# A change to a kernel

A Trainium2 kernel in raw Bass. Each change is traced through the code before it is run; then its result is given, and at the end why.

## The inputs

From the reference program:

~~~python
kernel_name = 'mk_lm_tower_d1_tok_ids1024_r4_0a50e3'
~~~

The reference program's inputs, by name, type and shape:

~~~text
x: int32 [4, 512]
L0_tok_e: float32 [8000, 256]
L0_attn_Wq: float32 [256, 256]
L0_attn_Wk: float32 [256, 256]
L0_attn_Wv: float32 [256, 256]
L0_ffn_W_r: float32 [256, 256]
L0_ffn_W_k: float32 [256, 256]
L0_ffn_W_v: float32 [256, 256]
L0_ffn_mu_r: float32 [256]
L0_ffn_mu_k: float32 [256]
~~~

## The kernel

This version passes the check below. Parts that the changes do not touch are left out, as marked.

~~~python
import concourse.bass as bass
from concourse import mybir
from contextlib import ExitStack
F32 = mybir.dt.float32
BF16 = mybir.dt.bfloat16
I32 = mybir.dt.int32
ALU = mybir.AluOpType
ACT = mybir.ActivationFunctionType
AX = mybir.AxisListType
B, T, C = 4, 512, 256
H, D = 16, 16
P = 128
NT = T // P
NC = C // P
GH = 4
NG = H // GH
NH = H // NC
VW = 32
LEAD = 6
SCALE = 1.0 / float(C) ** 0.5
EPS = 1e-5
Q_SLOTS = (0, 0, 0, 1, 1, 2)
K_SLOTS = (0, 1, 2, 0, 1, 0)
NS = len(Q_SLOTS)
KS = NS * D
NM = 3
WQ, WK, WV, WR, WF, WO = range(6)
TASKS = {
    (0, 1): ("oT", 2, -1), (2, 0): ("xT", 0, 1), (2, 1): ("mT", 1, 0), (3, 0): ("xT", 1, 1), (3, 1): ("qk", 0, 1),
    (4, 0): ("qk", 1, 1), (4, 1): ("oT", 3, -1), (5, 0): ("qk", 2, 1), (5, 1): ("qk", 3, 1), (6, 0): ("v", 0, 1),
    (6, 1): ("mT", 2, 0), (7, 0): ("v", 1, 1), (8, 1): ("oT", 0, 0), (9, 0): ("yT", 0, -1), (9, 1): ("yT", 1, -1),
    (10, 1): ("mT", 3, 0), (11, 0): ("fk", 0, -1), (12, 0): ("fk", 1, -1), (12, 1): ("oT", 1, 0),
    (13, 0): ("fr", 0, -1), (13, 1): ("fr", 1, -1), (14, 0): ("fv", 0, -1), (14, 1): ("mT", 0, 1),
    (15, 0): ("fv", 1, -1),
}
WEIGHT_TASKS = {(11, 0): ("w", WR, 1), (12, 0): ("w", WF, 1), (13, 0): ("w", WO, 1)}
PER_BATCH = {"oT": NG, "mT": NG, "xT": NC, "qk": 2 * NC, "v": NT // 2, "yT": NC, "fk": NC, "fr": NT // 2,
             "fv": NT // 2}
def build(nc, ids, e, wq, wk, wv, wr, wf, wo, mu, out):
    ctx = ExitStack()
    with ctx:
        def sb(name, shape, dt=F32):
            return ctx.enter_context(nc.sbuf_tensor(name, shape, dt))
        def pb(name, shape, dt=F32):
            return ctx.enter_context(nc.psum_tensor(name, shape, dt))
        def sem(name):
            return ctx.enter_context(nc.semaphore(name))
# ... lines 48 to 52 left out
        h_all = sb("h_all", [P, B * NT, C])
# ... lines 54 to 56 left out
        rest = sb("rest", [P, 2, T])
        pvT = sb("pvT", [P, T])
        attn = sb("attn", [P, NT, C])
        h2 = sb("h2", [P, NT, C])
        yn = sb("yn", [P, NT, C])
        ynT = sb("ynT", [P, NC, T + 1])
        dT = sb("dT", [P, NC, T])
        xrT = sb("xrT", [P, NC, T])
        xkT = sb("xkT", [P, NC, T])
        kaT = sb("kaT", [P, NC, T])
# ... lines 67 to 88 left out
        mT = sb("mT", [NM * GH * NT, P], BF16)
# ... lines 90 to 93 left out
        ps_bg = pb("ps_bg", [P, T])
# ... lines 95 to 99 left out
        w_psum, w_ready = sem("w_psum"), sem("w_ready")
# ... lines 101 to 107 left out
        part1_ready, rest_ready, part2_ready, rest2_ready, part3_ready = (
            sem("part1_ready"), sem("rest_ready"), sem("part2_ready"), sem("rest2_ready"), sem("part3_ready"))
# ... lines 110 to 113 left out
        ln_done = [sem("ln1_done"), sem("ln2_done")]
        rden_ready, h2_ready = sem("rden_ready"), sem("h2_ready")
        d_ready, mixed, squared = sem("d_ready"), sem("mixed"), sem("squared")
        y_ready, out_done = sem("y_ready"), sem("out_done")
        start_done = sem("start_done")
        full = {k: sem(f"{k}_full") for k in PER_BATCH}
        taken = {k: sem(f"{k}_taken") for k in PER_BATCH}
        def wait(eng, s, value):
            if not isinstance(value, int) or value > 0:
                eng.wait_ge(s, value)
        def nth(kind, i, b):
            return PER_BATCH[kind] * b + (i + 1)
        def tasks_of(cur, nxt, prv):
            on = {0: cur, 1: nxt, -1: prv}
            tasks = {at: t for at, t in TASKS.items() if on[t[2]]}
            return tasks | WEIGHT_TASKS if cur and not prv else tasks
        spare = [ps_bg, *(ps_st[i][:, k, :] for i in range(2) for k in range(2))]
        def bank_of(task, cur):
            if cur:
                return ps_bg[:, :]
            order = [t for _, t in sorted(TASKS.items()) if t[2] == task[2]]
            return spare[order.index(task) % len(spare)][:, :]
        block = ctx.enter_context(nc.Block())
        def weight_out(copy, m, bank):
            for c in range(NC):
                src = bank[:, c * C:(c + 1) * C]
                dst = wT[:, m, c, :]
                if m in (WQ, WK):
                    src = src.rearrange("p (c h d) -> p c h d", c=NC, h=NH)
                    dst = dst.rearrange("p (c d h) -> p c h d", c=NC, h=NH)
                last = copy(dst, src)
            return last
        @block.sync
        def _(sp):
            nc.sync.dma_start(id_i[:], ids).then_inc(ids_loaded, 16)
            for m, w in ((WQ, wq), (WK, wk), (WV, wv)):
                nc.sync.dma_start(w_nat[:, m, :, :], w.rearrange("(r p) c -> p r c", p=P)).then_inc(w_loaded, 16)
            for m, w in ((WR, wr), (WF, wf), (WO, wo)):
                nc.sync.dma_start(w_nat_mix[m], w.rearrange("(r p) c -> p r c", p=P)
                                  ).then_inc(w_mix_loaded, 16)
            nc.sync.dma_start(mu_c[:], mu).then_inc(mu_loaded, 16)
            sp.wait_ge(ones_ready, 1)
            nc.sync.dma_start(k_stack[KS:KS + NM, :, :], ones[:, :].unsqueeze(1).broadcast_to([NM, H, T])
                              ).then_inc(ones_filled, 16)
            def fill(c, b):
                wait(sp, part3_ready, 2 * NC * b + 2 * c + 2)
                wait(sp, st_ready, 2 * H * (b - 1) + 2 * NH * (c + 1))
                for s in range(NS):
                    for stack, slots, qk in ((q_stack, Q_SLOTS, 0), (k_stack, K_SLOTS, 1)):
                        nc.sync.dma_start(stack[s * D:(s + 1) * D, c * NH:(c + 1) * NH, :],
                                          qk_part[:, 2 * c + qk, slots[s], :]).then_inc(filled[c], 16)
            def fill_max(g, b):
                wait(sp, taken["mT"], nth("mT", g, b))
                wait(sp, st_ready, 2 * H * b + (8 * g + 8 - 2 * H))
                nc.sync.dma_start(q_stack[KS:KS + NM, g * GH:(g + 1) * GH, :], mT[:, :]).then_inc(m_filled[g % 2], 16)
            def iteration(b, cur, nxt, prv):
                for j in range(H):
                    if j == 0 and cur:
                        fill(1, b)
                    if j == 3 and cur:
                        fill_max(1, b)
                    if j == 7:
                        if cur:
                            fill_max(2, b)
                    if j == 8 and nxt:
                        fill(0, b + 1)
                    if j == 11 and cur:
                        fill_max(3, b)
                    if j == 14 and prv:
                        for i in range(2):
                            wait(sp, y_ready, 2 * (b - 1) + i + 1)
                            rows = out[:, bass.ds((b - 1) * NT + 2 * i, 2), :]
                            nc.sync.dma_start(rows, y[:, 2 * i:2 * i + 2, :]).then_inc(out_done, 16)
                    if j == 15 and nxt:
                        fill_max(0, b + 1)
            iteration(-1, False, True, False)
            iteration(0, True, True, False)
            for b in range(1, B - 1):
                iteration(b, True, True, True)
            iteration(B - 1, True, False, True)
            iteration(B, False, False, True)
            sp.wait_ge(out_done, 2 * 16 * B)
        @block.gpsimd
        def _(pool):
            nc.gpsimd.memset(ident[:], 0.0).then_inc(ident_zero, 1)
            nc.gpsimd.memset(ident_b[:], 0.0).then_inc(ident_zero, 1)
            pool.wait_ge(ident_zero, 2)
            for m in (ident, ident_b):
# ... lines 202 to 213 left out
            def rstd_of(ln, b):
                wait(pool, ln_stats[ln], b + 1)
                nc.gpsimd.tensor_scalar(rstd[:, ln, :], mean_var[:, ln, :, 1], EPS, None, ALU.add
                                        ).then_inc(ln_veps[ln], 1)
                wait(pool, ln_veps[ln], b + 1)
                nc.gpsimd.tensor_tensor(rstd[:, ln, :], rstd[:, ln, :], half[:], ALU.pow).then_inc(ln_rstd[ln], 1)
            def split_max(g, b):
# ... lines 221 to 231 left out
                wait(pool, m_step, 4 * gi + 4)
                nc.gpsimd.tensor_copy(m_part[:, 2, :], m_rest[:, 1, :]).then_inc(m_split, 1)
            def third_part(i, b):
                wait(pool, part2_ready, 2 * NC * b + (i + 1))
                nc.gpsimd.tensor_tensor(qk_part[:, i, 2, :], rest[:, i % 2, :], qk_part[:, i, 1, :], ALU.subtract
                                        ).then_inc(part3_ready, 1)
            def iteration(b, cur, nxt, prv):
                for j in range(H):
                    if j == 15 and b + 2 < B:
                        rstd_of(0, b + 2)
                    if j == 1 and nxt and not cur:
                        rstd_of(0, b + 1)
                        if not cur:
                            nc.gpsimd.memset(v_aug[:], 1.0).then_inc(consts_ready, 1)
                            pool.wait_ge(consts_ready, 3)
                            gather(1)
                    if j == 3 and cur and b + 2 < B:
                        gather(b + 2)
                    if j in (2, 6, 10) and cur:
                        split_max((j + 2) // 4, b)
                    if j == 14 and nxt:
                        split_max(0, b + 1)
                    if 1 <= j <= NT and cur:
                        kt = j - 1
                        wait(pool, taken["v"], nth("v", kt // 2, b))
                        wait(pool, pv_done, 4 * NG * b + (kt - 3))
                        nc.gpsimd.tensor_copy(v_aug[:, kt, :, 0:D], v_new[:, kt, :, :]).then_inc(v_copied, 1)
                    if j in (4, 5, 6) and nxt:
                        for i in ((0,), (1, 2), (3,))[j - 4]:
                            third_part(i, b + 1)
                    if j == 5 and prv and cur:
                        wait(pool, taken["oT"], nth("oT", 3, b - 1))
                        wait(pool, y_ready, 2 * (b - 1))
                        nc.gpsimd.tensor_tensor(h2[:], h_all[:, bass.ds((b - 1) * NT, NT), :], attn[:], ALU.add
                                                ).then_inc(h2_ready, 1)
                    if j == 8 and prv:
                        rstd_of(1, b - 1)
                    if j in (9, 10) and prv and cur:
                        c = j - 9
                        wait(pool, taken["yT"], nth("yT", c, b - 1))
                        wait(pool, mixed, 2 * NC * (b - 1))
                        nc.gpsimd.tensor_tensor(dT[:, c, :], ynT[:, c, 1:T + 1], ynT[:, c, 0:T], ALU.subtract
                                                ).then_inc(d_ready, 1)
                    if j == 11 and prv and cur:
                        for c in range(NC):
                            wait(pool, taken["fk"], nth("fk", c, b - 1))
                            nc.gpsimd.tensor_tensor(kaT[:, c, :], kaT[:, c, :], kaT[:, c, :], ALU.mult
                                                    ).then_inc(squared, 1)
            iteration(-1, False, True, False)
            iteration(0, True, True, False)
            for b in range(1, B - 1):
                iteration(b, True, True, True)
            iteration(B - 1, True, False, True)
            iteration(B, False, False, True)
        @block.scalar
        def _(act):
            for m in (WQ, WK, WV):
                act.wait_ge(w_psum, m + 1)
                weight_out(nc.scalar.copy, m, spare[m + 1]).then_inc(w_ready, 1)
            def exponentials(b, j, p):
                n = 2 * (H * b + j) + p
                wait(act, st_ready, n + 1)
                if p == 0 and j % GH == 0:
                    wait(act, pv_done, 4 * NG * b + (j - 4))
                nc.scalar.activation(probs[:, j % (2 * GH), 2 * p:2 * p + 2, :], ps_st[p][:, :, :], ACT.Exp,
                                     scale=SCALE).then_inc(exp_done, 1)
            def second_part(i, b):
                wait(act, rest_ready, 2 * NC * b + (i + 1))
                nc.scalar.copy(qk_part[:, i, 1, :], rest[:, i % 2, :]).then_inc(part2_ready, 1)
            def background(task, b, cur):
                kind, i, _ = task
                if kind in ("oT", "fv"):
                    return
                if kind == "w":
                    act.wait_ge(w_psum, i + 1)
                    weight_out(nc.scalar.copy, i, ps_bg).then_inc(w_ready, 1)
                    return
                bank = bank_of(task, cur)
                wait(act, full[kind], nth(kind, i, b))
                if kind == "xT":
                    wait(act, full["v"], 2 * b)
                    nc.scalar.copy(xnT[:, i, :], bank).then_inc(taken[kind], 1)
                if kind == "qk":
                    wait(act, filled[i // 2], 16 * 2 * NS * b)
                    nc.scalar.copy(qk_part[:, i, 0, :], bank).then_inc(part1_ready, 1)
                if kind == "v":
                    wait(act, v_copied, NT * b)
                    nc.scalar.copy(v_new[:, 2 * i:2 * i + 2, :, :].rearrange("p t h d -> p (t h d)"), bank
                                   ).then_inc(taken[kind], 1)
                if kind == "mT":
                    g = NG * b + i
                    wait(act, m_filled[(i + 1) % 2], 16 * (2 * b + (i + 1) // 2))
                    nc.scalar.copy(mT[:], bank[0:NM * GH * NT, 0:P // 2].bitcast(BF16)).then_inc(taken[kind], 1)
                if kind == "yT":
                    wait(act, mixed, 2 * NC * b)
                    nc.scalar.copy(ynT[:, i, 1:T + 1], bank).then_inc(taken[kind], 1)
                if kind == "fk":
                    wait(act, full["fv"], 2 * b)
                    nc.scalar.activation(kaT[:, i, :], bank, ACT.Relu).then_inc(taken[kind], 1)
                if kind == "fr":
                    wait(act, taken["fv"], 2 * b)
                    nc.scalar.activation(tanh[:, 2 * i:2 * i + 2, :].rearrange("p t c -> p (t c)"), bank,
                                         ACT.Tanh, scale=0.5).then_inc(taken[kind], 1)
            def iteration(b, cur, nxt, prv):
                tasks = tasks_of(cur, nxt, prv)
                for j in range(H):
                    done = j // GH - 2 if j % GH == 0 else None
                    if done is not None and (cur if done >= 0 else prv):
                        wait(act, pv_done, 4 * NG * b + (4 * done + 4))
                        wait(act, full["oT"], NG * b + done)
                        nc.scalar.copy(pvT[:], ps_pv[:]).then_inc(pvT_ready, 1)
                    for p in range(2):
                        if cur:
                            exponentials(b, j, p)
                        if (j, p) in tasks:
                            task = tasks[j, p]
                            background(task, b + task[2], cur)
                            if task[0] == "qk" and not cur:
                                second_part(task[1], b + task[2])
                        at = (j, 0) if p else (j - 1, 1)
                        if cur and at in tasks and tasks[at][0] == "qk":
                            second_part(tasks[at][1], b + tasks[at][2])
            iteration(-1, False, True, False)
            iteration(0, True, True, False)
            for b in range(1, B - 1):
                iteration(b, True, True, True)
            iteration(B - 1, True, False, True)
            iteration(B, False, False, True)
        @block.vector
        def _(dve):
            vocab = e.shape[0]
            dve.wait_ge(ids_loaded, 16)
            nc.vector.tensor_copy(id_f[:], id_i[:]).then_inc(id_step, 1)
            dve.wait_ge(id_step, 1)
# ... lines 366 to 371 left out
            def mask(b, t):
                dve.wait_ge(gathered[b], 16 * NT)
                n = b * NT + t
                nc.vector.tensor_scalar(h_all[:, n, :], h_all[:, n, :], known[:, n:n + 1], None, ALU.mult
                                        ).then_inc(masked, 1)
                dve.wait_ge(masked, n + 1)
            def ln_statistics(ln, b, t):
                src = h_all[:, b * NT + t, :] if ln == 0 else h2[:, t, :]
                nc.vector.bn_stats(stats[:, ln, t, :], src).then_inc(ln_var[ln], 1)
            def ln_aggregate(ln, b):
                wait(dve, ln_var[ln], NT * (b + 1))
                for t in range(NT):
                    last = nc.vector.bn_aggr(mean_var[:, ln, t, :], stats[:, ln, t, :])
                last.then_inc(ln_stats[ln], 1)
            def ln_apply(ln, b, tiles):
                wait(dve, ln_rstd[ln], b + 1)
                wait(dve, full["xT" if ln == 0 else "yT"], NC * b)
                for t in tiles:
                    src = h_all[:, b * NT + t, :] if ln == 0 else h2[:, t, :]
                    nc.vector.tensor_scalar((xn, yn)[ln][:, t, :], src, mean_var[:, ln, t, 0:1],
                                            rstd[:, ln, t:t + 1], ALU.subtract, ALU.mult).then_inc(ln_done[ln], 1)
            def maxima(b, head, g, tiles):
                for t in tiles:
                    n = 4 * H * b + (4 * head + t)
                    wait(dve, mx_ready, n + 1)
                    if head % GH == 0 and t == 0:
                        wait(dve, m_split, NG * b + (g - 1))
                    nc.vector.tensor_reduce(neg_max[:, g % 2, head % GH, t:t + 1], ps_mx[t % 2][:], AX.X, ALU.max,
                                            negate=True).then_inc(mx_reduced, 1)
            def background(task, b, cur):
                kind, i, _ = task
                bank = bank_of(task, cur)
                if kind == "qk":
                    n = 2 * NC * b + i
                    wait(dve, part1_ready, n + 1)
                    wait(dve, part3_ready, n - 1)
                    nc.vector.tensor_tensor(rest[:, i % 2, :], bank, qk_part[:, i, 0, :], ALU.subtract
                                            ).then_inc(rest_ready, 1)
                if kind == "oT":
                    wait(dve, full["oT"], nth("oT", i, b))
                    sums = bank.rearrange("p (t h w) -> p t h w", t=NT, h=GH)
                    wait(dve, taken["oT"], NG * b + i)
                    nc.vector.reciprocal(rden[:], sums[:, :, :, D]).then_inc(rden_ready, 1)
                    wait(dve, rden_ready, NG * b + (i + 1))
                    if i == 0:
                        wait(dve, h2_ready, b)
                    dst = attn[:, :, i * GH * D:(i + 1) * GH * D].rearrange("p t (h d) -> p t h d", h=GH)
                    nc.vector.tensor_tensor(dst, sums[:, :, :, 0:D], rden[:, :, :].unsqueeze(3).broadcast_to([P, NT, GH, D]),
                                            ALU.mult).then_inc(taken["oT"], 1)
                if kind == "fv":
                    wait(dve, full["fv"], nth("fv", i, b))
                    wait(dve, taken["fr"], nth("fr", i, b))
                    wait(dve, out_done, 16 * 2 * b)
                    flat = lambda a: a[:, 2 * i:2 * i + 2, :].rearrange("p t c -> p (t c)")
                    nc.vector.scalar_tensor_tensor(flat(y), flat(tanh), 1.0, bank, ALU.add, ALU.mult
                                                   ).then_inc(taken["fv"], 1)
                    wait(dve, taken["fv"], nth("fv", i, b))
                    nc.vector.scalar_tensor_tensor(flat(y), flat(y), 0.5, flat(h2), ALU.mult, ALU.add
                                                   ).then_inc(y_ready, 1)
                if kind == "fk" and not cur:
                    wait(dve, taken["fk"], nth("fk", i, b))
                    nc.vector.tensor_tensor(kaT[:, i, :], kaT[:, i, :], kaT[:, i, :], ALU.mult).then_inc(squared, 1)
            def mix(m, dst, b):
                wait(dve, full["fr"], 2 * b)
                for c in range(NC):
                    wait(dve, d_ready, NC * b + (c + 1))
                    nc.vector.scalar_tensor_tensor(dst[:, c, :], dT[:, c, :], mu_c[:, m, c:c + 1],
                                                   ynT[:, c, 0:T], ALU.mult, ALU.add).then_inc(mixed, 1)
            def iteration(b, cur, nxt, prv):
                tasks = tasks_of(cur, nxt, prv)
                for j in range(H):
                    head, ahead = (j + LEAD) % H, (j + LEAD) // H
                    todo = [0, 1, 2, 3] if (nxt if ahead else cur) else []
                    if b < 0 and j == 0:
                        for t in range(NT):
                            mask(0, t)
                            ln_statistics(0, 0, t)
                        ln_aggregate(0, 0)
                    if 11 <= j < 15 and b + 2 < B:
                        mask(b + 2, j - 11)
                        ln_statistics(0, b + 2, j - 11)
                    if j == 15 and b + 2 < B:
                        ln_aggregate(0, b + 2)
                    if j < 2 and nxt:
                        ln_apply(0, b + 1, (2 * j, 2 * j + 1))
                    if j == 6 and prv:
                        if not cur:
                            wait(dve, taken["oT"], nth("oT", 3, b - 1))
                            wait(dve, y_ready, 2 * (b - 1))
                            nc.vector.tensor_tensor(h2[:], h_all[:, (b - 1) * NT:b * NT, :], attn[:], ALU.add
                                                    ).then_inc(h2_ready, 1)
                        wait(dve, h2_ready, b)
                    if j in (6, 7) and prv:
                        for t in (2 * (j - 6), 2 * (j - 6) + 1):
                            ln_statistics(1, b - 1, t)
                    if j == 7 and prv:
                        ln_aggregate(1, b - 1)
                    for p in range(2):
                        if todo:
                            maxima(b + ahead, head, head // GH, todo[2 * p:2 * p + 1])
                        if (j, p) in tasks:
                            background(tasks[j, p], b + tasks[j, p][2], cur)
                        if j == 8 and prv:
                            ln_apply(1, b - 1, (2 * p, 2 * p + 1))
                        if todo:
                            maxima(b + ahead, head, head // GH, todo[2 * p + 1:2 * p + 2])
                    if j == 10 and prv:
                        if not cur:
                            for c in range(NC):
                                wait(dve, taken["yT"], nth("yT", c, b - 1))
                                nc.vector.tensor_tensor(dT[:, c, :], ynT[:, c, 1:T + 1], ynT[:, c, 0:T], ALU.subtract
                                                        ).then_inc(d_ready, 1)
                        wait(dve, mu_loaded, 16)
                        mix(1, xkT, b - 1)
                    if j == (11 if cur else 10) and prv:
                        mix(0, xrT, b - 1)
            iteration(-1, False, True, False)
            iteration(0, True, True, False)
            for b in range(1, B - 1):
                iteration(b, True, True, True)
            iteration(B - 1, True, False, True)
            iteration(B, False, False, True)
        @block.tensor
        def _(pe):
            def transpose_weight(m, src, bank):
                for c in range(NC):
                    for r in range(NC):
                        last = nc.tensor.transpose(bank[:, c * C + r * P:c * C + (r + 1) * P],
                                                   src[:, r, c * P:(c + 1) * P], ident[:])
                last.then_inc(w_psum, 1)
# ... lines 502 to 505 left out
            def scores_transposed(b, j, p):
                n = 2 * (H * b + j) + p
                if p == 0 and j % GH == 0:
                    g = j // GH
                    wait(pe, m_filled[g % 2], 16 * (2 * b + (g // 2 + 1)))
                wait(pe, exp_done, n - 1)
                for i in range(2):
                    kt = 2 * p + i
                    last = nc.tensor.matmul(ps_st[p][:, i, :], k_stack[0:KS + NM, j, kt * P:(kt + 1) * P],
                                            q_stack[0:KS + NM, j, :], start=True, stop=True)
                last.then_inc(st_ready, 1)
            def scores_for_max(b, head, tiles):
                if head % NH == 0 and tiles[0] == 0:
                    wait(pe, filled[head // NH], 16 * 2 * NS * (b + 1))
                for t in tiles:
                    n = 4 * H * b + (4 * head + t)
                    wait(pe, mx_reduced, n - 1)
                    nc.tensor.matmul(ps_mx[t % 2][:], q_stack[0:KS, head, t * P:(t + 1) * P], k_stack[0:KS, head, :],
                                     start=True, stop=True).then_inc(mx_ready, 1)
# ... lines 525 to 532 left out
                                            probs[:, (g % 2) * GH + h, kt, :], start=(kt == 0), stop=(kt == NT - 1),
                                            tile_position=(0, h * VW))
                last.then_inc(pv_done, 1)
            def background(task, b, cur):
                kind, i, _ = task
                bank = ps_bg if kind == "w" else bank_of(task, cur)
                mm, last = nc.tensor.matmul, None
                if kind == "w":
                    wait(pe, w_mix_loaded, 3 * 16)
                    transpose_weight(i, w_nat_mix[i], bank)
                    return
# ... lines 544 to 588 left out
                            last = mm(bank[:, t * C:(t + 1) * C], kaT[:, c, tok * P:(tok + 1) * P], wT[:, WO, c, :],
                                      start=(c == 0), stop=(c == NC - 1))
                last.then_inc(full[kind], 1)
            def out_of_bank(task, b):
                kind, i, who = task
                if kind == "w":
                    wait(pe, w_ready, i + 1)
                else:
                    wait(pe, rest_ready if kind == "qk" else taken[kind], nth(kind, i, b + who))
            def iteration(b, cur, nxt, prv):
                order = [t for _, t in sorted(tasks_of(cur, nxt, prv).items())]
                if cur and b == 0:
                    for task in [t for _, t in sorted(TASKS.items()) if t[2] == 1]:
                        out_of_bank(task, b - 1)
                    pe.wait_ge(ones_filled, 16)
                    pe.wait_ge(consts_ready, 3)
                def task_at(j, p):
                    task = tasks_of(cur, nxt, prv).get((j, p))
                    if task is None:
                        return
                    n = order.index(task)
                    if not cur and n >= len(spare):
                        out_of_bank(order[n - len(spare)], b)
                    elif cur and n > 0:
                        out_of_bank(order[n - 1], b)
                    elif n == 0 and b == 0:
                        pass
                    elif n == 0 and b > 0:
                        out_of_bank([t for at, t in sorted(TASKS.items()) if b < B or t[2] < 1][-1], b - 1)
                    elif n > 0 and n <= 3 and b < 0:
                        wait(pe, w_ready, n)
                    background(task, b + task[2], cur)
                for j in range(H):
                    head, ahead = (j + LEAD) % H, (j + LEAD) // H
                    def maximum(t):
                        if nxt if ahead else cur:
                            scores_for_max(b + ahead, head, (t,))
                    if cur:
                        scores_transposed(b, j, 0)
                    maximum(0)
                    task_at(j, 0)
                    maximum(1)
                    if cur:
                        scores_transposed(b, j, 1)
                    maximum(2)
                    g = j // GH - 1
                    if cur if g >= 0 else prv:
                        weighted_sums(b + (0 if g >= 0 else -1), g % NG, j % GH)
                    task_at(j, 1)
                    maximum(3)
            iteration(-1, False, True, False)
            iteration(0, True, True, False)
            for b in range(1, B - 1):
                iteration(b, True, True, True)
            iteration(B - 1, True, False, True)
            iteration(B, False, False, True)
def kernel(x, L0_tok_e, L0_attn_Wq, L0_attn_Wk, L0_attn_Wv, L0_ffn_W_r, L0_ffn_W_k, L0_ffn_W_v, L0_ffn_mu_r,
           L0_ffn_mu_k):
    import numpy as np
# ... lines 648 to 658 left out
    args = [nc.dram_tensor(n, a.shape, mybir.dt.from_np(a.dtype), kind="ExternalInput").ap()
            for n, a in arrays.items()]
    out = nc.dram_tensor("out", (B * NT * P, C), F32, kind="ExternalOutput").ap()
# ... lines 662 to 665 left out
~~~

## The check

Each version is built for the chip and then run in the instruction-level simulator with its race detector on. The run must end, and the outputs must be finite and agree with the reference within bounds. A version can fail by a data race, a semaphore race, a deadlock, NaN or inf, wrong values, a read of memory that it has not written, or a refusal by the build. The simulator fills memory that was never written with NaN and refuses most reads of bytes that still belong to an earlier tile. The race detector takes semaphore waits and drains, with what follows from them, as order. Queue order serves between TensorE's matmuls and transposes, except in the row-tile case below; on another engine it does not order a compute instruction's write after an earlier compute instruction's read, whatever the distance. It also counts as data races, when nothing orders them, two engines on one PSUM bank and 32-partition quadrant, reads included; two matmuls from different row tiles of one tiling mode into one bank and quadrant; and two Pool instructions in which different Q7 cores both read or both write the same 16 partitions, the cores being counted from each operand's start partition. A wait on an engine's compute instruction covers its earlier compute instructions. Most reads of SBUF or PSUM bytes last written under another tensor's name are refused, padding included.

## Change 1, to the kernel above

~~~diff
--- before.py
+++ after.py
@@ -26,14 +26,14 @@
 NM = 3
 WQ, WK, WV, WR, WF, WO = range(6)
 TASKS = {
-    (0, 1): ("oT", 2, -1), (2, 0): ("xT", 0, 1), (2, 1): ("mT", 1, 0), (3, 0): ("xT", 1, 1), (3, 1): ("qk", 0, 1),
-    (4, 0): ("qk", 1, 1), (4, 1): ("oT", 3, -1), (5, 0): ("qk", 2, 1), (5, 1): ("qk", 3, 1), (6, 0): ("v", 0, 1),
-    (6, 1): ("mT", 2, 0), (7, 0): ("v", 1, 1), (8, 1): ("oT", 0, 0), (9, 0): ("yT", 0, -1), (9, 1): ("yT", 1, -1),
-    (10, 1): ("mT", 3, 0), (11, 0): ("fk", 0, -1), (12, 0): ("fk", 1, -1), (12, 1): ("oT", 1, 0),
-    (13, 0): ("fr", 0, -1), (13, 1): ("fr", 1, -1), (14, 0): ("fv", 0, -1), (14, 1): ("mT", 0, 1),
-    (15, 0): ("fv", 1, -1),
+    (0, 0): ("fr", 1, -2), (0, 1): ("oT", 2, -1), (1, 0): ("fv", 0, -2), (1, 1): ("xT", 0, 1), (2, 0): ("fv", 1, -2),
+    (2, 1): ("mT", 1, 0), (3, 0): ("xT", 1, 1), (3, 1): ("qk", 0, 1), (4, 0): ("qk", 1, 1), (4, 1): ("oT", 3, -1),
+    (5, 1): ("qk", 2, 1), (6, 0): ("qk", 3, 1), (6, 1): ("mT", 2, 0), (8, 0): ("v", 0, 1), (8, 1): ("oT", 0, 0),
+    (9, 1): ("v", 1, 1), (10, 1): ("mT", 3, 0), (11, 0): ("yT", 0, -1), (11, 1): ("yT", 1, -1), (12, 1): ("oT", 1, 0),
+    (13, 1): ("fk", 0, -1), (14, 0): ("fk", 1, -1), (14, 1): ("mT", 0, 1), (15, 0): ("fr", 0, -1),
 }
-WEIGHT_TASKS = {(11, 0): ("w", WR, 1), (12, 0): ("w", WF, 1), (13, 0): ("w", WO, 1)}
+WEIGHT_TASKS = {(11, 0): ("w", WR, 0), (12, 0): ("w", WF, 0), (13, 0): ("w", WO, 0)}
+LATER = {(1, 0): (9, 0), (2, 0): (9, 1)}
 PER_BATCH = {"oT": NG, "mT": NG, "xT": NC, "qk": 2 * NC, "v": NT // 2, "yT": NC, "fk": NC, "fr": NT // 2,
              "fv": NT // 2}
 def build(nc, ids, e, wq, wk, wv, wr, wf, wo, mu, out):
@@ -57,10 +57,10 @@
         rest = sb("rest", [P, 2, T])
         pvT = sb("pvT", [P, T])
         attn = sb("attn", [P, NT, C])
-        h2 = sb("h2", [P, NT, C])
+        h2 = sb("h2", [P, 2, NT, C])
         yn = sb("yn", [P, NT, C])
         ynT = sb("ynT", [P, NC, T + 1])
-        dT = sb("dT", [P, NC, T])
+        dT = rest
         xrT = sb("xrT", [P, NC, T])
         xkT = sb("xkT", [P, NC, T])
         kaT = sb("kaT", [P, NC, T])
@@ -123,16 +123,21 @@
                 eng.wait_ge(s, value)
         def nth(kind, i, b):
             return PER_BATCH[kind] * b + (i + 1)
-        def tasks_of(cur, nxt, prv):
-            on = {0: cur, 1: nxt, -1: prv}
-            tasks = {at: t for at, t in TASKS.items() if on[t[2]]}
-            return tasks | WEIGHT_TASKS if cur and not prv else tasks
+        def tasks_of(b):
+            tasks = {at: (kind, i, b + who) for at, (kind, i, who) in TASKS.items() if 0 <= b + who < B}
+            if b == 0:
+                tasks |= WEIGHT_TASKS
+            if b >= B:
+                tasks = {LATER.get(at, at): t for at, t in tasks.items()}
+            return dict(sorted(tasks.items()))
         spare = [ps_bg, *(ps_st[i][:, k, :] for i in range(2) for k in range(2))]
-        def bank_of(task, cur):
-            if cur:
-                return ps_bg[:, :]
-            order = [t for _, t in sorted(TASKS.items()) if t[2] == task[2]]
-            return spare[order.index(task) % len(spare)][:, :]
+        bank_of, occupant_before, latest = {}, {}, {m + 1: ("w", m, 0) for m in (WQ, WK, WV)}
+        for b in range(-1, B + 2):
+            for n, task in enumerate(tasks_of(b).values()):
+                k = 0 if 0 <= b < B else n % len(spare)
+                bank_of[task] = spare[k][:, :]
+                occupant_before[task] = latest.get(k)
+                latest[k] = task
         block = ctx.enter_context(nc.Block())
         def weight_out(copy, m, bank):
             for c in range(NC):
@@ -166,7 +171,8 @@
                 wait(sp, taken["mT"], nth("mT", g, b))
                 wait(sp, st_ready, 2 * H * b + (8 * g + 8 - 2 * H))
                 nc.sync.dma_start(q_stack[KS:KS + NM, g * GH:(g + 1) * GH, :], mT[:, :]).then_inc(m_filled[g % 2], 16)
-            def iteration(b, cur, nxt, prv):
+            def iteration(b):
+                nxt, cur, prv, prv2 = (0 <= b + who < B for who in (1, 0, -1, -2))
                 for j in range(H):
                     if j == 0 and cur:
                         fill(1, b)
@@ -179,19 +185,15 @@
                         fill(0, b + 1)
                     if j == 11 and cur:
                         fill_max(3, b)
-                    if j == 14 and prv:
+                    if j == (3 if cur else 10) and prv2:
                         for i in range(2):
-                            wait(sp, y_ready, 2 * (b - 1) + i + 1)
-                            rows = out[:, bass.ds((b - 1) * NT + 2 * i, 2), :]
+                            wait(sp, y_ready, 2 * (b - 2) + i + 1)
+                            rows = out[:, (b - 2) * NT + 2 * i:(b - 2) * NT + 2 * i + 2, :]
                             nc.sync.dma_start(rows, y[:, 2 * i:2 * i + 2, :]).then_inc(out_done, 16)
                     if j == 15 and nxt:
                         fill_max(0, b + 1)
-            iteration(-1, False, True, False)
-            iteration(0, True, True, False)
-            for b in range(1, B - 1):
-                iteration(b, True, True, True)
-            iteration(B - 1, True, False, True)
-            iteration(B, False, False, True)
+            for b in range(-1, B + 2):
+                iteration(b)
             sp.wait_ge(out_done, 2 * 16 * B)
         @block.gpsimd
         def _(pool):
@@ -235,9 +237,10 @@
                 wait(pool, part2_ready, 2 * NC * b + (i + 1))
                 nc.gpsimd.tensor_tensor(qk_part[:, i, 2, :], rest[:, i % 2, :], qk_part[:, i, 1, :], ALU.subtract
                                         ).then_inc(part3_ready, 1)
-            def iteration(b, cur, nxt, prv):
+            def iteration(b):
+                nxt, cur, prv, prv2 = (0 <= b + who < B for who in (1, 0, -1, -2))
                 for j in range(H):
-                    if j == 15 and b + 2 < B:
+                    if j == 13 and b + 2 < B:
                         rstd_of(0, b + 2)
                     if j == 1 and nxt and not cur:
                         rstd_of(0, b + 1)
@@ -256,33 +259,29 @@
                         wait(pool, taken["v"], nth("v", kt // 2, b))
                         wait(pool, pv_done, 4 * NG * b + (kt - 3))
                         nc.gpsimd.tensor_copy(v_aug[:, kt, :, 0:D], v_new[:, kt, :, :]).then_inc(v_copied, 1)
-                    if j in (4, 5, 6) and nxt:
-                        for i in ((0,), (1, 2), (3,))[j - 4]:
+                    if j in (5, 7) and nxt:
+                        for i in (j - 5, j - 4):
                             third_part(i, b + 1)
-                    if j == 5 and prv and cur:
+                    if j == 6 and prv and cur:
                         wait(pool, taken["oT"], nth("oT", 3, b - 1))
-                        wait(pool, y_ready, 2 * (b - 1))
-                        nc.gpsimd.tensor_tensor(h2[:], h_all[:, bass.ds((b - 1) * NT, NT), :], attn[:], ALU.add
+                        wait(pool, y_ready, 2 * (b - 2))
+                        nc.gpsimd.tensor_tensor(h2[:, (b - 1) % 2], h_all[:, (b - 1) * NT:b * NT, :], attn[:], ALU.add
                                                 ).then_inc(h2_ready, 1)
-                    if j == 8 and prv:
+                    if j == 9 and prv:
                         rstd_of(1, b - 1)
-                    if j in (9, 10) and prv and cur:
-                        c = j - 9
-                        wait(pool, taken["yT"], nth("yT", c, b - 1))
-                        wait(pool, mixed, 2 * NC * (b - 1))
-                        nc.gpsimd.tensor_tensor(dT[:, c, :], ynT[:, c, 1:T + 1], ynT[:, c, 0:T], ALU.subtract
-                                                ).then_inc(d_ready, 1)
-                    if j == 11 and prv and cur:
+                    if j == 12 and prv and cur:
+                        for c in range(NC):
+                            wait(pool, taken["yT"], nth("yT", c, b - 1))
+                            wait(pool, mixed, 2 * NC * (b - 1))
+                            nc.gpsimd.tensor_tensor(dT[:, c, :], ynT[:, c, 1:T + 1], ynT[:, c, 0:T], ALU.subtract
+                                                    ).then_inc(d_ready, 1)
+                    if j == 15 and prv and cur:
                         for c in range(NC):
                             wait(pool, taken["fk"], nth("fk", c, b - 1))
                             nc.gpsimd.tensor_tensor(kaT[:, c, :], kaT[:, c, :], kaT[:, c, :], ALU.mult
                                                     ).then_inc(squared, 1)
-            iteration(-1, False, True, False)
-            iteration(0, True, True, False)
-            for b in range(1, B - 1):
-                iteration(b, True, True, True)
-            iteration(B - 1, True, False, True)
-            iteration(B, False, False, True)
+            for b in range(-1, B + 2):
+                iteration(b)
         @block.scalar
         def _(act):
             for m in (WQ, WK, WV):
@@ -298,15 +297,15 @@
             def second_part(i, b):
                 wait(act, rest_ready, 2 * NC * b + (i + 1))
                 nc.scalar.copy(qk_part[:, i, 1, :], rest[:, i % 2, :]).then_inc(part2_ready, 1)
-            def background(task, b, cur):
-                kind, i, _ = task
+            def background(task):
+                kind, i, b = task
                 if kind in ("oT", "fv"):
                     return
                 if kind == "w":
                     act.wait_ge(w_psum, i + 1)
                     weight_out(nc.scalar.copy, i, ps_bg).then_inc(w_ready, 1)
                     return
-                bank = bank_of(task, cur)
+                bank = bank_of[task]
                 wait(act, full[kind], nth(kind, i, b))
                 if kind == "xT":
                     wait(act, full["v"], 2 * b)
@@ -332,8 +331,9 @@
                     wait(act, taken["fv"], 2 * b)
                     nc.scalar.activation(tanh[:, 2 * i:2 * i + 2, :].rearrange("p t c -> p (t c)"), bank,
                                          ACT.Tanh, scale=0.5).then_inc(taken[kind], 1)
-            def iteration(b, cur, nxt, prv):
-                tasks = tasks_of(cur, nxt, prv)
+            def iteration(b):
+                nxt, cur, prv, prv2 = (0 <= b + who < B for who in (1, 0, -1, -2))
+                tasks = tasks_of(b)
                 for j in range(H):
                     done = j // GH - 2 if j % GH == 0 else None
                     if done is not None and (cur if done >= 0 else prv):
@@ -344,19 +344,15 @@
                         if cur:
                             exponentials(b, j, p)
                         if (j, p) in tasks:
-                            task = tasks[j, p]
-                            background(task, b + task[2], cur)
-                            if task[0] == "qk" and not cur:
-                                second_part(task[1], b + task[2])
+                            kind, i, whose = tasks[j, p]
+                            background(tasks[j, p])
+                            if kind == "qk" and not cur:
+                                second_part(i, whose)
                         at = (j, 0) if p else (j - 1, 1)
                         if cur and at in tasks and tasks[at][0] == "qk":
-                            second_part(tasks[at][1], b + tasks[at][2])
-            iteration(-1, False, True, False)
-            iteration(0, True, True, False)
-            for b in range(1, B - 1):
-                iteration(b, True, True, True)
-            iteration(B - 1, True, False, True)
-            iteration(B, False, False, True)
+                            second_part(*tasks[at][1:])
+            for b in range(-1, B + 2):
+                iteration(b)
         @block.vector
         def _(dve):
             vocab = e.shape[0]
@@ -376,7 +372,7 @@
                                         ).then_inc(masked, 1)
                 dve.wait_ge(masked, n + 1)
             def ln_statistics(ln, b, t):
-                src = h_all[:, b * NT + t, :] if ln == 0 else h2[:, t, :]
+                src = h_all[:, b * NT + t, :] if ln == 0 else h2[:, b % 2, t, :]
                 nc.vector.bn_stats(stats[:, ln, t, :], src).then_inc(ln_var[ln], 1)
             def ln_aggregate(ln, b):
                 wait(dve, ln_var[ln], NT * (b + 1))
@@ -387,7 +383,7 @@
                 wait(dve, ln_rstd[ln], b + 1)
                 wait(dve, full["xT" if ln == 0 else "yT"], NC * b)
                 for t in tiles:
-                    src = h_all[:, b * NT + t, :] if ln == 0 else h2[:, t, :]
+                    src = h_all[:, b * NT + t, :] if ln == 0 else h2[:, b % 2, t, :]
                     nc.vector.tensor_scalar((xn, yn)[ln][:, t, :], src, mean_var[:, ln, t, 0:1],
                                             rstd[:, ln, t:t + 1], ALU.subtract, ALU.mult).then_inc(ln_done[ln], 1)
             def maxima(b, head, g, tiles):
@@ -398,9 +394,9 @@
                         wait(dve, m_split, NG * b + (g - 1))
                     nc.vector.tensor_reduce(neg_max[:, g % 2, head % GH, t:t + 1], ps_mx[t % 2][:], AX.X, ALU.max,
                                             negate=True).then_inc(mx_reduced, 1)
-            def background(task, b, cur):
-                kind, i, _ = task
-                bank = bank_of(task, cur)
+            def background(task, cur):
+                kind, i, b = task
+                bank = bank_of[task]
                 if kind == "qk":
                     n = 2 * NC * b + i
                     wait(dve, part1_ready, n + 1)
@@ -426,7 +422,7 @@
                     nc.vector.scalar_tensor_tensor(flat(y), flat(tanh), 1.0, bank, ALU.add, ALU.mult
                                                    ).then_inc(taken["fv"], 1)
                     wait(dve, taken["fv"], nth("fv", i, b))
-                    nc.vector.scalar_tensor_tensor(flat(y), flat(y), 0.5, flat(h2), ALU.mult, ALU.add
+                    nc.vector.scalar_tensor_tensor(flat(y), flat(y), 0.5, flat(h2[:, b % 2]), ALU.mult, ALU.add
                                                    ).then_inc(y_ready, 1)
                 if kind == "fk" and not cur:
                     wait(dve, taken["fk"], nth("fk", i, b))
@@ -437,8 +433,9 @@
                     wait(dve, d_ready, NC * b + (c + 1))
                     nc.vector.scalar_tensor_tensor(dst[:, c, :], dT[:, c, :], mu_c[:, m, c:c + 1],
                                                    ynT[:, c, 0:T], ALU.mult, ALU.add).then_inc(mixed, 1)
-            def iteration(b, cur, nxt, prv):
-                tasks = tasks_of(cur, nxt, prv)
+            def iteration(b):
+                nxt, cur, prv, prv2 = (0 <= b + who < B for who in (1, 0, -1, -2))
+                tasks = tasks_of(b)
                 for j in range(H):
                     head, ahead = (j + LEAD) % H, (j + LEAD) // H
                     todo = [0, 1, 2, 3] if (nxt if ahead else cur) else []
@@ -447,35 +444,36 @@
                             mask(0, t)
                             ln_statistics(0, 0, t)
                         ln_aggregate(0, 0)
-                    if 11 <= j < 15 and b + 2 < B:
-                        mask(b + 2, j - 11)
-                        ln_statistics(0, b + 2, j - 11)
-                    if j == 15 and b + 2 < B:
+                    if j in (9, 11) and b + 2 < B:
+                        for t in (j - 9, j - 8):
+                            mask(b + 2, t)
+                            ln_statistics(0, b + 2, t)
+                    if j == 11 and b + 2 < B:
                         ln_aggregate(0, b + 2)
                     if j < 2 and nxt:
                         ln_apply(0, b + 1, (2 * j, 2 * j + 1))
-                    if j == 6 and prv:
+                    if j == 7 and prv:
                         if not cur:
                             wait(dve, taken["oT"], nth("oT", 3, b - 1))
-                            wait(dve, y_ready, 2 * (b - 1))
-                            nc.vector.tensor_tensor(h2[:], h_all[:, (b - 1) * NT:b * NT, :], attn[:], ALU.add
+                            wait(dve, y_ready, 2 * (b - 2))
+                            nc.vector.tensor_tensor(h2[:, (b - 1) % 2], h_all[:, (b - 1) * NT:b * NT, :], attn[:], ALU.add
                                                     ).then_inc(h2_ready, 1)
                         wait(dve, h2_ready, b)
-                    if j in (6, 7) and prv:
-                        for t in (2 * (j - 6), 2 * (j - 6) + 1):
+                    if j in (7, 8) and prv:
+                        for t in (2 * (j - 7), 2 * (j - 7) + 1):
                             ln_statistics(1, b - 1, t)
-                    if j == 7 and prv:
+                    if j == 8 and prv:
                         ln_aggregate(1, b - 1)
                     for p in range(2):
                         if todo:
                             maxima(b + ahead, head, head // GH, todo[2 * p:2 * p + 1])
                         if (j, p) in tasks:
-                            background(tasks[j, p], b + tasks[j, p][2], cur)
-                        if j == 8 and prv:
+                            background(tasks[j, p], cur)
+                        if j == 10 and prv:
                             ln_apply(1, b - 1, (2 * p, 2 * p + 1))
                         if todo:
                             maxima(b + ahead, head, head // GH, todo[2 * p + 1:2 * p + 2])
-                    if j == 10 and prv:
+                    if j == 12 and prv:
                         if not cur:
                             for c in range(NC):
                                 wait(dve, taken["yT"], nth("yT", c, b - 1))
@@ -483,14 +481,10 @@
                                                         ).then_inc(d_ready, 1)
                         wait(dve, mu_loaded, 16)
                         mix(1, xkT, b - 1)
-                    if j == (11 if cur else 10) and prv:
+                    if j == (13 if cur else 12) and prv:
                         mix(0, xrT, b - 1)
-            iteration(-1, False, True, False)
-            iteration(0, True, True, False)
-            for b in range(1, B - 1):
-                iteration(b, True, True, True)
-            iteration(B - 1, True, False, True)
-            iteration(B, False, False, True)
+            for b in range(-1, B + 2):
+                iteration(b)
         @block.tensor
         def _(pe):
             def transpose_weight(m, src, bank):
@@ -533,9 +527,9 @@
                                             probs[:, (g % 2) * GH + h, kt, :], start=(kt == 0), stop=(kt == NT - 1),
                                             tile_position=(0, h * VW))
                 last.then_inc(pv_done, 1)
-            def background(task, b, cur):
-                kind, i, _ = task
-                bank = ps_bg if kind == "w" else bank_of(task, cur)
+            def background(task):
+                kind, i, b = task
+                bank = bank_of[task]
                 mm, last = nc.tensor.matmul, None
                 if kind == "w":
                     wait(pe, w_mix_loaded, 3 * 16)
@@ -589,44 +583,35 @@
                             last = mm(bank[:, t * C:(t + 1) * C], kaT[:, c, tok * P:(tok + 1) * P], wT[:, WO, c, :],
                                       start=(c == 0), stop=(c == NC - 1))
                 last.then_inc(full[kind], 1)
-            def out_of_bank(task, b):
-                kind, i, who = task
+            def out_of_bank(task):
+                kind, i, b = task
                 if kind == "w":
                     wait(pe, w_ready, i + 1)
                 else:
-                    wait(pe, rest_ready if kind == "qk" else taken[kind], nth(kind, i, b + who))
-            def iteration(b, cur, nxt, prv):
-                order = [t for _, t in sorted(tasks_of(cur, nxt, prv).items())]
-                if cur and b == 0:
-                    for task in [t for _, t in sorted(TASKS.items()) if t[2] == 1]:
-                        out_of_bank(task, b - 1)
+                    wait(pe, rest_ready if kind == "qk" else taken[kind], nth(kind, i, b))
+            def iteration(b):
+                nxt, cur, prv, prv2 = (0 <= b + who < B for who in (1, 0, -1, -2))
+                tasks = tasks_of(b)
+                if b == 0:
+                    for task in tasks_of(-1).values():
+                        out_of_bank(task)
                     pe.wait_ge(ones_filled, 16)
                     pe.wait_ge(consts_ready, 3)
-                def task_at(j, p):
-                    task = tasks_of(cur, nxt, prv).get((j, p))
-                    if task is None:
-                        return
-                    n = order.index(task)
-                    if not cur and n >= len(spare):
-                        out_of_bank(order[n - len(spare)], b)
-                    elif cur and n > 0:
-                        out_of_bank(order[n - 1], b)
-                    elif n == 0 and b == 0:
-                        pass
-                    elif n == 0 and b > 0:
-                        out_of_bank([t for at, t in sorted(TASKS.items()) if b < B or t[2] < 1][-1], b - 1)
-                    elif n > 0 and n <= 3 and b < 0:
-                        wait(pe, w_ready, n)
-                    background(task, b + task[2], cur)
                 for j in range(H):
                     head, ahead = (j + LEAD) % H, (j + LEAD) // H
+                    def task_at(place):
+                        task = tasks.get((j, place))
+                        if task is not None:
+                            if occupant_before[task] is not None:
+                                out_of_bank(occupant_before[task])
+                            background(task)
                     def maximum(t):
                         if nxt if ahead else cur:
                             scores_for_max(b + ahead, head, (t,))
                     if cur:
                         scores_transposed(b, j, 0)
                     maximum(0)
-                    task_at(j, 0)
+                    task_at(0)
                     maximum(1)
                     if cur:
                         scores_transposed(b, j, 1)
@@ -634,14 +619,10 @@
                     g = j // GH - 1
                     if cur if g >= 0 else prv:
                         weighted_sums(b + (0 if g >= 0 else -1), g % NG, j % GH)
-                    task_at(j, 1)
+                    task_at(1)
                     maximum(3)
-            iteration(-1, False, True, False)
-            iteration(0, True, True, False)
-            for b in range(1, B - 1):
-                iteration(b, True, True, True)
-            iteration(B - 1, True, False, True)
-            iteration(B, False, False, True)
+            for b in range(-1, B + 2):
+                iteration(b)
 def kernel(x, L0_tok_e, L0_attn_Wq, L0_attn_Wk, L0_attn_Wv, L0_ffn_W_r, L0_ffn_W_k, L0_ffn_W_v, L0_ffn_mu_r,
            L0_ffn_mu_k):
     import numpy as np
~~~

### Trace

1. The diff in order.
   - `TASKS`, `WEIGHT_TASKS` and `LATER`: fr 1 and fv 0/1 move to two iterations after their batch. xT, qk, v, yT and fk move to other places.
   - `h2` becomes `[P, 2, NT, C]`, and `dT = rest`.
   - `tasks_of(b)` returns absolute batches. Tables `bank_of` and `occupant_before` replace functions.
   - Sync: the output DMA moves to j 3 or 10, for batch b-2.
   - Pool: rstd at 13, third parts at 5 and 7, h2 at 6, rstd 1 at 9, dT at 12, squares at 15.
   - Scalar: task lookup only.
   - Vector: mask/stats at 9 and 11, h2 stats at 7 and 8, ln 1 apply at 10, mixes at 12 and 13.
   - Tensor: bank waits come from `occupant_before`. Loops run b = -1..5.

   Left out in part: background, gather, kernel, split_max and weighted_sums.

2. Space and shapes. `h2` grows by 4*256*4 = 4096 bytes per partition, and dropping `dT` frees 2*512*4 = 4096, so the net is zero. `rest` is `[P, 2, T]` F32 and `dT` was `[P, NC, T]` with NC = 2, so the indices agree under one tensor name. `h2[:, b % 2]` is `[P, NT, C]`, matching `attn` and `flat`. All operands remain SBUF on Pool.

3. Does Pool overwrite `rest` as `dT` while it is still read? At b=1, `third_part` 2 and 3 run at j=7 and read both halves, and dT is written at j=12 by the same engine. Queue order does not cover write after read. At j=9, `rstd_of(1, 0)` increments `ln_veps[1]` and Pool waits `ln_veps[ln], b + 1`. That wait on a Pool instruction covers the earlier ones. Scalar's reads end before `part2_ready`, on which each third part waits. Vector's writes come before those, through `rest_ready`. This is ordered.

4. Does Vector overwrite `dT` as `rest` while `mix` still reads? Batch 0 is mixed in iteration 1 at j=12 and 13. The next rest write is qk 0 in iteration 2 at (3,1). At (1,0), Vector runs fv 0 for batch 0, increments `taken["fv"]` and waits `taken["fv"], nth("fv", i, b)` on itself, which covers the mixes. Pool's dT write was already covered by `d_ready`. Iteration 3 has no qk, so iteration 2's dT meets no later rest write.
   - The next dT write, by Pool, waits `mixed, 2 * NC * (b - 1)`.
   - At b=4 Vector writes dT after `taken["yT"]` for batch 3; Scalar's copy behind it waited `mixed` 12, all earlier mixes.

   No gap is left.

5. h2 slots. Batch b-1 goes to slot (b-1)%2; its former holder is batch b-3, whose last read is the second fv instruction, counted by `y_ready`. `wait(pool, y_ready, 2 * (b - 2))` covers batches 0..b-3. At b=3 that is 2, batch 0; at b=4 Vector waits for 4, batches 0 and 1, while batch 2 sits in slot 0 for fv at (9,0). Statistics on Vector follow `wait(dve, h2_ready, b)`. `attn` is rewritten by oT 0 at (8,1) only after `h2_ready` b, given at j=6.

6. Bank table, b=-1. The nine tasks take banks 0,1,2,3,4,0,1,2,3. xT 1, qk 0 and qk 1 inherit WQ, WK and WV, so they wait for `w_ready` 1, 2 and 3. qk 3 waits for xT 0, v 0 for xT 1, v 1 for qk 0 and mT 0 for qk 1. b=0 then waits for all nine before scores use ps_st. During b=0..3 every task is on bank 0 and waits for its predecessor, weight tasks included. qk releases through `rest_ready`, which follows Scalar's `part1_ready`.

7. Bank table, b=4. Order: fr 1 (batch 2), oT 2, oT 3, fv 0, fv 1 (batch 2, moved by `LATER`), yT 0, yT 1, fk 0, fk 1, fr 0, in banks 0,1,2,3,4,0,1,2,3,4. oT 2 lands on `ps_st[0][:, 0]`, but its table predecessor is v 0 of batch 0, long gone. Do the last exponentials still read that bank? oT 2 consumes `pvT`, which Scalar copies at j=0 of b=4, after all of iteration 3's exponentials in its queue, with `pvT_ready` on the copy. Waiting on that copy covers them. The PE's wait is in a left-out line; the passing kernel needs it too, for the data itself, and its position against the copy is unchanged. Later tasks on ps_st follow it on the same queue. b=5 uses banks 0, 1, 2 after yT 0, yT 1 and fk 0.

8. Vector's in-place state. `ln_aggregate(0, b+2)` at j=11 writes mean_var that `ln_apply(0, b+1)` read at j=0 and 1; the self-wait on `masked` at j=9 covers the read. Pool's rstd write at 13 waits for `ln_stats`. For ln 1, apply at j=10 is followed by self-waits on `rden_ready` in oT tasks before the next statistics at j=7. Both close.

9. kaT, tanh, y and the mixed tiles. Relu of batch b waits `full["fv"], 2 * b`. The previous fv runs in the same iteration at (1,0) and (2,0), or at (9,0) and (9,1) when b=4, ahead of (13,1). fr waits `taken["fv"], 2 * b`: fr 0 of batch 3 at (15,0) follows fv of batch 2. y of batch 2 waits `out_done` 64, reached by Sync at j=3 of iterations 2 and 3. `mix` waits `full["fr"], 2 * b`, met by fr 1 at (0,0). These waits cover every reuse.

10. Can engines wait in a circle? Trace b=2.
    - Vector statistics 7 and 8, Pool rstd 9, apply 10, yT 11, dT 12, mix 12, fk 13, mix 13, fr 0 at 15, squares 15: each follows its producer.
    - Vector qk 2 at (5,1) needs third part 0, and qk 3 at (6,0) needs 0 and 1. Pool does both at j=5. Scalar's second parts at (4,0) and (4,1) feed them.
    - Fill 0 at Sync j=8 needs third parts 0 and 1, before head 0 at j=10.
    - Sync's output wait at j=3 comes after `fill_max(1)` and needs fv from (1,0) and (2,0).
    - At b=0 and 1, Vector's mask input, gathered by Pool at j=3, is used at j=9.

    No circle appears.

11. Shared semaphores. `h2_ready`, `d_ready` and `squared` are raised by Pool for batches 0..2 and by Vector for batch 3. Vector had already waited for Pool's counts of the first two. For `squared`, Relu of batch 3 follows fv of batch 2, which consumed them. The order is fixed.

12. Forecast. No fault was found. The riskiest new access is `dT` over `rest`. Pool's side is closed by `wait(pool, ln_veps[ln], b + 1)` and Vector's by its self-wait on `taken["fv"]`. The remaining doubt is in left-out PE waits and weighted_sums, chiefly at the b=4 handover of ps_st. A pass is expected.

Verdict before the run: it passes the check (chance of passing: 85 in 100).

### Result

The version passed the check.

## Why change 1 passed

A near version failed with a data race:

~~~text
PsumBankConflict: PSUM bank conflict (core 0): PE WRITE(ps_st0) and the earlier Activation READ(ps_st0) both use PSUM bank 0, partitions 0-31, and nothing orders them: the earlier instruction is Activation instruction #2 and engine PE is only synchronized with Activation instructions through #0.
Prior Instruction I-621 : ACT TensorCopy out=[dt.float32@wT_set+256:[[3072, 128], [128, 2], [1, 8], [8, 16]]] in=[dt.float32@ps_st0_set+256:[[1024, 128], [1, 256]]]  update:S[w_ready]++1
[cut]
~~~

From that version to this one (the hunks that bear on the fault; 6 others are left out):

~~~diff
--- before.py
+++ after.py
@@ -132,5 +132,5 @@
             return dict(sorted(tasks.items()))
         spare = [ps_bg, *(ps_st[i][:, k, :] for i in range(2) for k in range(2))]
-        bank_of, occupant_before, latest = {}, {}, {}
+        bank_of, occupant_before, latest = {}, {}, {m + 1: ("w", m, 0) for m in (WQ, WK, WV)}
         for b in range(-1, B + 2):
             for n, task in enumerate(tasks_of(b).values()):
~~~

The easiest place to break is the first use of the weight banks. Before the loops Scalar empties WQ, WK and WV from `spare[m + 1]`, the banks that xT 1, qk 0 and qk 1 write at b = -1; without a wait on `w_ready`, xT 1 can write its bank while it is still being copied out. The passing kernel held them with `elif n > 0 and n <= 3 and b < 0: wait(pe, w_ready, n)`, which the change deletes. Its replacement is the seed `{m + 1: ("w", m, 0) for m in (WQ, WK, WV)}`: `occupant_before` then names a weight and `out_of_bank` waits `w_ready` for 1, 2 and 3.

The near version has `latest` empty, so those tasks find None and skip the wait. Its message shows this: the Activation read is of `ps_st0_set+256`, written to `wT_set+256`, updating `w_ready`. That is the second half of WQ's copy out of `spare[1]`. The PE write is not named; it is likely xT 1, the first task there. The deciding rule, that an unordered PE write and Activation read of one bank and quadrant conflict, is in the message and agrees with the Trainium skill's page on PSUM.

The new `dT = rest` holds through Pool's wait on `ln_veps` and Vector's self-wait on `taken["fv"]`; the two `h2` slots hold through `y_ready`.

The trace in hindsight. The forecast was right. Step 6 decided it: the nine tasks take banks 0,1,2,3,4,0,1,2,3 and xT 1, qk 0 and qk 1 wait for `w_ready` 1, 2 and 3, the very waits that the near version lacked. Recounted: the `y_ready` values 2 and 4, `mixed` 12, `out_done` 64 and the ten banks at b = 4 all agree. Step 7 rested on a left-out PE wait for `pvT_ready`, and step 11 on the left-out PE use of `squared`. The pass settles both for the simulator's order; it settles nothing about the chip.

To carry over. When hand-written bank waits are replaced by a computed table of previous occupants, check that the table starts with whatever used the banks before the first loop trip, here the weight copies.
